# Two linear-attention layers, softmax then convolutional ReLU, over sixteen images

A Trainium2 kernel in raw Bass, and a series of changes to it. Each change is traced through the code, then its result is given.

The kernel takes sixteen 256-channel 64 x 64 images through a softmax linear-attention layer and then a ReLU linear-attention layer that adds convolved queries, keys and values, worked in two pairs per image. The five engines each run their own program in `nc.Block()`, and only hand-written semaphores with running counts order them. Setup splits the query-key-value and convolution weights into float16 high and low parts and stores the layer-two parts in `w1_d` and `wc_d`, from which the sync engine reloads them for every pair. Per image the tensor engine projects chunks of 512 columns into `PS` banks, the scalar engine computes exponentials and copies, and the vector and gpsimd engines do reductions, scaling and residual sums. Buffers such as `CW`, `QM` and the `PS` banks alternate by index, and large tensors such as `RAW`, `KBUF` and `TF` are views of bytes that other phases use.

## The inputs

The reference program's inputs, by name, type and shape:

~~~text
x: float32 [16, 256, 64, 64]
L0_conv_W_qkv: float32 [384, 256]
L0_conv_W_out: float32 [256, 128]
L0_conv_b_out: float32 [256]
L0_conv_g_norm: float32 [256]
L0_conv_g_out: float32 [256]
L1_conv_w_qkv: float32 [768, 256]
L1_conv_w_dw: float32 [768, 1, 5, 5]
L1_conv_w_pw: float32 [96, 8, 8]
L1_conv_w_proj: float32 [256, 512]
L1_conv_bn_gamma: float32 [256]
L1_conv_bn_beta: float32 [256]
L1_conv_bn_mean: float32 [256]
L1_conv_bn_var: float32 [256]
~~~

## The kernel

This version passes the check below. Parts that the changes do not touch are left out, as marked.

~~~python
from contextlib import ExitStack
import math
import numpy as np
import concourse.bass as bass
from concourse import mybir
F32, F16 = mybir.dt.float32, mybir.dt.float16
ALU, ACT = mybir.AluOpType, mybir.ActivationFunctionType
AX = mybir.AxisListType.X
RMAX = bass.bass_isa.ReduceOp.max
IMAGES, CH, H, W = 16, 256, 64, 64
N = H * W
P = 128
KT = CH // P
C = 512
NC = N // C
HALF = N // 2
TP = 124
DU = 9
HEADS0, D0 = 4, 32
HID = HEADS0 * D0
D1 = 8
PAIRS = 2
QUADS = 4
TY = 3
TAPS = 5
RB = 4
EK = 4
NH = 4
NB = H // RB
WP = W + TAPS - 1
GCOL = TAPS * D1 * RB
CONVS = QUADS * TY
SLOTS = CONVS + 2 * TY
WS = 1024.0
XS0, XS1 = 1024.0, 64.0
PROJ = 1.0 / (WS * XS1)
CI, CONE, CG8, CM32, CM8, CMGT, CTS, CSEL = (128 * j for j in range(8))
CSC = CSEL + 32
# ... lines 39 to 53 left out
def bc(ap, shape):
    return ap.broadcast_to(shape)
def two_layers(nc, x, cst, w0t, vecs, woutt, w1t, pwp, dwp, wpd, wpa, out):
    ctx = ExitStack()
    with ctx:
        def sb(name, shape, dt=F32):
            return ctx.enter_context(nc.sbuf_tensor(name, shape, dt))
        def sem(name):
            return ctx.enter_context(nc.semaphore(name))
        w1_d = nc.dram_tensor("w1_split", (PAIRS, P, 2 * KT * TY * P), F16, kind="Internal").ap()
        wc_d = nc.dram_tensor("wc_split", (PAIRS * CONVS, P, 4 * 2 * GCOL), F16, kind="Internal").ap()
        X = sb("X", [P, KT, N])
        XN = sb("XN", [P, NC, 2, KT, C], F16)
        QKV = sb("QKV", [P, TY, 2, RB, NB + 1, WP], F16)
        CT = sb("CT", [P, 2, 4, NB * WP], F16)
        CW = sb("CW", [P, 2, 4, 2, TAPS, 32], F16)
        OK = sb("OK", [P, 2 * C])
        OV = sb("OV", [P, 2 * C])
        OQ = sb("OQ", [P, 2, 2 * C])
        QA = sb("QA", [P, RB, 2 * C])
        KTb = sb("KTb", [P, 2, 4, P])
        VTb = sb("VTb", [P, 2, 4, P + 1])
        DN = sb("DN", [P, 2, C])
        W0 = sb("W0", [P, 2, KT, 3 * HID], F16)
        W1 = sb("W1", [P, 2, KT, TY, P], F16)
        WOUT = sb("WOUT", [P, CH])
        WPD = sb("WPD", [P, PAIRS, CH])
        WPA = sb("WPA", [P, 2, CH])
        CO = sb("CO", [P, CSC + CNUM])
        I16 = sb("I16", [P, P], F16)
        PD = sb("PD", [P, CH])
        PA = sb("PA", [P, CH])
        KVM = sb("KVM", [P, P])
        KVS = sb("KVS", [P, P])
        DM = sb("DM", [P, P])
        DMD = sb("DMD", [P, P])
        KS = sb("KS", [P, 2])
        ST = sb("ST", [P, KT, NC, 6])
        MV = sb("MV", [P, KT, 2])
        G4 = sb("G4", [P, 4, 2])
        RS = sb("RS", [P, KT])
        NBI = sb("NBI", [P, KT])
        VEC = sb("VEC", [P, 10, KT])
        MX = sb("MX", [P, 3, 4])
        KSC = sb("KSC", [P, 1])
        SCA = sb("SCA", [P, 1])
        KMX = sb("KMX", [P, NC])
        KB = sb("KB", [P, 2])
        SK = sb("SK", [P, EK + 2])
        QX = sb("QX", [P, 2, 4, HEADS0])
        QSM = sb("QSM", [P, 2, 4, HEADS0])
        QR = sb("QR", [P, 2, 4, HEADS0])
        flat = QKV[:, :, :, :, :, :].rearrange("p a b c d e -> p (a b c d e)").bitcast(F32)
        KBUF, QS, VT = (flat[:, j * N:(j + 1) * N] for j in range(3))
        EKT = KTb
        ctf = CT[:, :, :, :].rearrange("p a b c -> p (a b c)").bitcast(F32)
        HB = ctf[:, 0:NH * KT * C].rearrange("p (s k n) -> p s k n", s=NH, k=KT)
        qaf = QA[:, :, :].rearrange("p a b -> p (a b)")
        SQ = OQ[:, :, :].rearrange("p s (k n) -> p s k n", k=KT)
        SQS = qaf[:, 2 * C:4 * C].rearrange("p (s n) -> p s n", s=2)
        INV = qaf[:, 4 * C:6 * C].rearrange("p (s n) -> p s n", s=2)
        QM = qaf[:, 6 * C:8 * C].rearrange("p (s n) -> p s n", s=2)
        MM = OV[:, 0:CH]
        SM = OV[:, CH:CH + P]
        QF, FD, QN = (ctf[:, a * C:b * C].rearrange("p (s n) -> p s n", n=C) for a, b in ((0, 3), (3, 5), (5, 7)))
# ... lines 119 to 123 left out
        RAW = xf.bitcast(F32).rearrange("p (c k n) -> p c k n", c=NC, k=KT)
        PW = flat[:, 0:96 * 8]
        DW = flat[:, 1024:1024 + 96 * 20]
        TF = flat[:, 4096:4096 + 2 * 4 * GCOL].rearrange("p (s g n) -> p s g n", s=2, g=4)
        PS = ctx.enter_context(nc.psum_tensor("PS", [P, 8, C], F32))
# ... lines 129 to 131 left out
        def const(j):
            return CO[:, CSC + j:CSC + j + 1]
# ... lines 134 to 165 left out
        def gate(eng, semaphore, value):
            eng.wait_ge(semaphore, value)
            eng.sem_inc(s_gate, 1)
        def slot_steps(n):
            q = n // TY
            steps = {0: [("sel", q - 2, 0), ("trans", q - 1, 0)],
                     1: [("trans", q - 1, 1), ("den", q - 2, 0), ("p", q - 2, 0), ("kv", q - 1, 0)],
                     2: [("den", q - 2, 1), ("kv", q - 1, 1)]}[n % TY]
            steps = [s for s in steps if 0 <= s[1] < QUADS]
            if n == 1:
                steps += [("turn", 0, 0)]
            if n == 2:
                steps += [("weights", 0, 0)]
            if n == CONVS:
                steps += [("q", 0, 0), ("q", 0, 1), ("q", 0, 2)]
            if n == CONVS + 2:
                steps += [("fd", 0, 0), ("fd", 0, 1)]
            return steps
        def rows(ap, b0, nb, t):
            return ap.rearrange("p (b t w) -> p b t w", t=RB, w=W)[:, b0:b0 + nb, t, :]
        def unit(n):
            return n // RB % TY, n % RB, n // (RB * TY)
        def units_of(ty):
            return RB * TY + RB * (ty + 1)
        def half_rows(part, k, half, t):
            return XN[:, half * NC // 2:(half + 1) * NC // 2, part, k, :].rearrange(
                "p c (b t w) -> p c b t w", t=RB, w=W)[:, :, :, t, :]
        def padded(ty, part, b0, nb, t):
            return QKV[:, ty, part, (t + 2) % RB, b0 + (t + 2) // RB:b0 + (t + 2) // RB + nb, 2:2 + W]
        def stretch(ty, part, ci):
            t = ci // DU
            at = (WP + NB * WP - DU * TP if t < 2 else 0) + TP * (ci % DU)
            return QKV[:, ty, part, t, :, :].rearrange("p b w -> p (b w)")[:, at:at + TP]
        HB8 = C // W
        DBANK = (4, 0)
        VBANK = (5, 7)
        @block.sync
        def _(sp):
            ld = [(CO[:, :], cst), (W0F, w0t.rearrange("(k p) n -> p k n", p=P)),
                  (W1F, w1t.rearrange("(k p) n -> p k n", p=P)), (PW, pwp), (DW, dwp), (WOUT[:, :], woutt),
                  (WPD[:, :, :], wpd.rearrange("q p n -> p q n"))]
            ld += [(VEC[:, 0:7, :], vecs)]
            for d, s in ld:
                sp.dma_start(d, s).then_inc(s_load, 16)
            for n in range(PAIRS * CONVS):
                sp.wait_ge(s_low, n + 1)
                sp.dma_start(wc_d[n], CW[:, n % 2, :, :, :, :].rearrange("p g h x m -> p (g h x m)")).then_inc(s_wc[n % 2], 16)
            for q in range(PAIRS):
                sp.wait_ge(s_w1f, q + 1)
                sp.dma_start(w1_d[q], W1S[:, q, :, :, :].rearrange("p h k n -> p (h k n)")).then_inc(s_w1s, 16)
            sp.wait_ge(s_w1s, 16 * PAIRS)
            for m in range(2):
                sp.wait_ge(s_wc[m], 16 * PAIRS * CONVS // 2)
            def raw(img):
                for h in range(2):
                    for k in range(KT):
                        cs = slice(h * NC // 2, (h + 1) * NC // 2)
                        sp.dma_start(RAW[:, cs, k, :],
                                     x_v[img, :, k, h * HALF:(h + 1) * HALF].rearrange("p (c n) -> p c n", n=C)
                                     ).then_inc(s_raw[h], 16)
            def output_weights(pp, pair, q):
                sp.wait_ge(s_p, pp * QUADS + q + 1)
                sp.dma_start(WPA[:, q % 2, :], wpa[pair * QUADS + q]).then_inc(s_wpa[q % 2], 16)
            raw(0)
            with sp.Fori(0, IMAGES) as img:
                for h in range(2):
                    sp.wait_ge(s_out[h], img * 16 + 16)
                    sp.dma_start(X[:, :, h * HALF:(h + 1) * HALF], x_v[img, :, :, h * HALF:(h + 1) * HALF]).then_inc(s_x[h], 16)
                with sp.Fori(0, PAIRS) as pair:
                    pp = img * PAIRS + pair
                    sp.wait_ge(s_pj, pp * TY * NC + 1)
                    sp.dma_start(W1[:, :, :, :, :].rearrange("p h k t n -> p (h k t n)"), w1_d[pair]).then_inc(s_w1, 16)
                    for n in range(CONVS):
                        q, ty = n // TY, n % TY
                        sp.wait_ge(s_conv, pp * CONVS + n + 1)
                        sp.dma_start(CW[:, n % 2, :, :, :, :].rearrange("p g h x m -> p (g h x m)"),
                                     wc_d[pair * CONVS + n]).then_inc(s_cw[n % 2], 16)
                        if q == 0:
                            sp.wait_ge(s_plo, pp * TY * NC + units_of(ty))
                        for g in range(4):
                            src = QKV[32 * q + 8 * g:32 * q + 8 * g + 8, ty, :, :, :, :]
# ... lines 247 to 252 left out
                    output_weights(pp, pair, QUADS - 1)
                sp.wait_ge(s_pj, (img + 1) * PAIRS * TY * NC + 1)
                for h in range(2):
                    for m in range(2):
                        sp.wait_ge(s_qa[h][m], (img + 1) * PAIRS * (QUADS // 2) * 16)
                raw((img + 1) % IMAGES)
                for h in range(2):
                    sp.wait_ge(s_fin, (img * PAIRS + 1) * 2 * NC + (h + 1) * NC + 3)
                    sp.dma_start(out_v[img, :, :, h * HALF:(h + 1) * HALF], X[:, :, h * HALF:(h + 1) * HALF]).then_inc(s_out[h], 16)
            for h in range(2):
                sp.wait_ge(s_out[h], 16 * IMAGES + 16)
                sp.wait_ge(s_raw[h], 16 * KT * (IMAGES + 1))
        @block.gpsimd
        def _(pool):
            pool.wait_ge(s_set, 1)
            pool.partition_all_reduce(MX[:, 1, :], MX[:, 0, :], P, RMAX).then_inc(s_allmax, 1)
            pool.memset(VTb[:, :, :, P:P + 1], 1.0).then_inc(s_one, 1)
            def take_q(pp, c):
                t, bh = c % RB, c // RB
                if c >= 3:
                    pool.wait_ge(s_fd, pp * NC + c - 2)
                    pool.wait_ge(s_fq, pp * NC + c - 2)
                elif c == 0:
                    pool.wait_ge(s_conv, pp * CONVS + CONVS + 2)
                pool.tensor_tensor(QF[:, c % 3, :].rearrange("p (b w) -> p b w", w=W),
                                   padded(2, 0, HB8 * bh, HB8, t), padded(2, 1, HB8 * bh, HB8, t),
                                   ALU.add).then_inc(s_qf, 1)
            def affine(c, s, signal, src):
                for k in range(KT):
                    pool.tensor_scalar(HB[:, s, k, :], src(k, c), RS[:, k:k + 1], NBI[:, k:k + 1],
                                       ALU.mult, ALU.add).then_inc(signal, 1)
# ... lines 284 to 336 left out
        def attend0(act, img, d):
            cols = slice(d * C, (d + 1) * C)
            act.wait_ge(s_kmx, img * NC + d + 1)
            act.activation(KBUF[:, cols], PS[:, 2 + d % 2, :], ACT.Copy).then_inc(s_kc, 1)
            act.wait_ge(s_vp, img * NC + d + 1)
            act.activation(VT[:, cols], PS[:, VBANK[d % 2], :], ACT.Copy, scale=KSC[:, 0:1]).then_inc(s_vc, 1)
            act.wait_ge(s_qsub, img * NC + d + 1)
            act.activation(QM[:, d % 2, :], QM[:, d % 2, :], ACT.Exp, scale=KSC[:, 0:1]).then_inc(s_qe, 1)
        @block.scalar
        def _(act):
# ... lines 347 to 359 left out
            def rstd(count):
                act.wait_ge(s_gvar, count)
                act.activation(RS[:, :], G4[:, 2, :], ACT.Ln, bias=const(E_GN)).then_inc(s_gln, 1)
                act.wait_ge(s_gln, count)
                act.activation(RS[:, :], RS[:, :], ACT.Exp, scale=-0.5).then_inc(s_grs, 1)
            def rms(c, img, ready, ln, inv, used, shift):
                act.wait_ge(ready, img * NC + c + 1)
                if c >= 2:
                    act.wait_ge(used, img * NC + c - 1)
                act.activation(INV[:, c % 2, :], PS[:, c % 2, :], ACT.Ln, bias=const(E_RMS)).then_inc(ln, 1)
                act.wait_ge(ln, img * NC + c + 1)
                act.activation(INV[:, c % 2, :], INV[:, c % 2, :], ACT.Exp, scale=-0.5, bias=const(shift)).then_inc(inv, 1)
            def invert(pp, c):
                act.wait_ge(s_fd, pp * NC + c + 1)
                if c >= 2:
                    act.wait_ge(s_fq, pp * NC + c - 1)
                act.activation(FD[:, c % 2, :], PS[:, 4 + c % 2, :], ACT.Ln, bias=const(E_DEN)).then_inc(s_fln, 1)
                act.wait_ge(s_fln, pp * NC + c + 1)
                act.activation(FD[:, c % 2, :], FD[:, c % 2, :], ACT.Exp, scale=-1.0).then_inc(s_fex, 1)
            rstd(1)
            with act.Fori(0, IMAGES) as img:
                act.wait_ge(s_gn, img * 2 + 1)
                for c in range(-2, NC + 5):
# ... lines 383 to 392 left out
                    if c == NC + 4:
                        for h in range(EK):
                            act.wait_ge(s_kb, img + 1)
                            kh = KBUF[:, h * N // EK:(h + 1) * N // EK]
                            act.activation(kh, kh, ACT.Exp, scale=KSC[:, 0:1], bias=KB[:, 1:2], accum_out=SK[:, h:h + 1]).then_inc(s_ke, 1)
                    if 0 <= c - 5 < NC:
                        act.wait_ge(s_qt, img * NC + c - 4)
# ... lines 400 to 422 left out
                for c in range(NC):
                    act.wait_ge(s_h1, img * 2 * NC + 2 * c + 2)
                    act.activation(XN[:, c, 0, :, :], HB[:, c % NH, :, :], ACT.Copy).then_inc(s_hi1, 1)
                act.wait_ge(s_pad, (img + 1) * TY * RB * 3)
                with act.Fori(0, PAIRS) as pair:
                    pp = img * PAIRS + pair
# ... lines 429 to 433 left out
                    for u in range(DU):
# ... lines 435 to 437 left out
                        act.activation(KTb[0:TP, u % 2, :, :].rearrange("p j m -> p (j m)"), PS[0:TP, DBANK[u % 2], :], ACT.Relu,
                                       scale=MX[0:TP, 1, 1:2]).then_inc(s_dk, 1)
                    for n in range(SLOTS):
                        for what, q, h in slot_steps(n):
# ... lines 442 to 461 left out
                        if n < CONVS and n % TY != 1:
                            q, ty = n // TY, n % TY
                            act.wait_ge(s_conv, pp * CONVS + n + 3)
                            if ty == 0 and q >= 1:
                                act.wait_ge(s_at, pp * 2 * QUADS + 2 * q)
# ... lines 467 to 469 left out
                            act.activation((OK[:, :] if ty == 0 else OQ[:, q % 2, :]).rearrange("p (a b) -> p a b", a=2),
                                           PS[:, 2 * (n % 2):2 * (n % 2) + 2, :], ACT.Relu, scale=SCA[:, 0:1]).then_inc(s_ev[ty], 1)
                    for c in range(2, NC):
                        invert(pp, c)
                rstd(img * 2 + 3)
        @block.vector
        def _(dve):
            V = nc.vector
            chain = [0]
            def link(ins):
                chain[0] += 1
                ins.then_inc(s_setg, 1)
                dve.wait_ge(s_setg, chain[0])
            dve.sem_inc(s_pj, 1)
            dve.sem_inc(s_conv, 2)
            dve.sem_inc(s_p, 2)
            dve.sem_inc(s_fin, 3)
            dve.wait_ge(s_load, 16 * 8)
            for k in range(KT):
                link(V.tensor_scalar(W0F[:, k, :], W0F[:, k, :], VEC[:, 0, k:k + 1], CH ** 0.5, ALU.mult, ALU.mult))
            for j, a in enumerate((W0F, W1F, PW, DW)):
                link(V.tensor_reduce(MX[:, 0, j:j + 1], a if j > 1 else a.rearrange("p k n -> p (k n)"), AX, ALU.max,
                                     apply_absolute_value=True))
# ... lines 493 to 505 left out
            for q in range(PAIRS):
                part = W1F[:, :, q * TY * P:(q + 1) * TY * P]
                link(V.tensor_copy(W1S[:, q, 0, :, :], part))
                V.tensor_tensor(W1S[:, q, 1, :, :], part, W1S[:, q, 0, :, :], ALU.subtract).then_inc(s_w1f, 1)
            dve.wait_ge(s_seta, 3)
            link(V.tensor_tensor(VEC[:, 7, :], VEC[:, 7, :], VEC[:, 3, :], ALU.mult))
            link(V.tensor_tensor(VEC[:, 9, :], VEC[:, 1, :], VEC[:, 2, :], ALU.mult))
            link(V.tensor_tensor(VEC[:, 8, :], VEC[:, 5, :], VEC[:, 7, :], ALU.mult))
            link(V.tensor_tensor(VEC[:, 8, :], VEC[:, 4, :], VEC[:, 8, :], ALU.subtract))
            pwv = PW.rearrange("p (g x o t) -> p g x o t", o=8, x=1, t=1)
            dwv = DW.rearrange("p (g x o t) -> p g x o t", x=TAPS, o=1, t=RB)
            for n in range(PAIRS * CONVS):
                for g in range(4):
                    if n >= 2:
                        dve.wait_ge(s_low, n - 1)
                    V.tensor_tensor(TF[:, n % 2, g, :].rearrange("p (x o t) -> p x o t", x=TAPS, t=RB),
                                    bc(pwv[:, 4 * n + g], [P, TAPS, 8, RB]), bc(dwv[:, 4 * n + g], [P, TAPS, 8, RB]),
                                    ALU.mult).then_inc(s_tw, 1)
                dve.wait_ge(s_hiw, n + 1)
                V.tensor_tensor(CW[:, n % 2, :, 1, :, :].rearrange("p g x m -> p g (x m)"), TF[:, n % 2, :, :],
                                CW[:, n % 2, :, 0, :, :].rearrange("p g x m -> p g (x m)"), ALU.subtract).then_inc(s_low, 1)
            def stats(c, src):
                for k in range(KT):
                    V.bn_stats(ST[:, k, c, :], src(k, c)).then_inc(s_bn, 1)
            def of_raw(k, c):
                return RAW[:, c, k, :]
            def of_x(k, c):
                return X[:, k, c * C:(c + 1) * C]
            LINKS = 7
            def step(ins, value):
                ins.then_inc(s_dchain, 1)
                dve.wait_ge(s_dchain, value)
            def moments(count):
                done = (count - 1) * LINKS
                gate(dve, s_bn, count * KT * NC)
                V.bn_aggr(MV[:, 0, :], ST[:, 0, :, :].rearrange("p a b -> p (a b)")).then_inc(s_dchain, 1)
                step(V.bn_aggr(MV[:, 1, :], ST[:, 1, :, :].rearrange("p a b -> p (a b)")), done + 2)
                step(V.tensor_copy(G4[:, 0, :], MV[:, :, 0]), done + 3)
                step(V.tensor_tensor(G4[:, 1, :], MV[:, :, 0], MV[:, :, 0], ALU.mult), done + 4)
                V.tensor_tensor(G4[:, 1, :], MV[:, :, 1], G4[:, 1, :], ALU.add).then_inc(s_gin, 1)
            def variance(count):
                done = (count - 1) * LINKS + 4
                dve.wait_ge(s_gavg, count)
                step(V.tensor_copy(G4[:, 0:2, :], PS[:, 7, 0:4].rearrange("p (a b) -> p a b", a=2)), done + 1)
                step(V.tensor_tensor(G4[:, 2, :], G4[:, 0, :], G4[:, 0, :], ALU.mult), done + 2)
                V.tensor_tensor(G4[:, 2, :], G4[:, 1, :], G4[:, 2, :], ALU.subtract).then_inc(s_gvar, 1)
            def affine_map(count, scale):
                dve.wait_ge(s_grs, count)
                step(V.tensor_scalar(RS[:, :], RS[:, :], scale, None, ALU.mult), count * LINKS)
                V.scalar_tensor_tensor(out=NBI[:, :], in0=G4[:, 0, :], scalar=-1.0, in1=RS[:, :], op0=ALU.mult,
                                       op1=ALU.mult).then_inc(s_gn, 1)
# ... lines 557 to 562 left out
            affine_map(1, 1.0)
            def relu_q(pp, c):
                dve.wait_ge(s_qf, pp * NC + c + 1)
                V.tensor_scalar(QF[:, c % 3, :], QF[:, c % 3, :], 0.0, MX[:, 1, 1:2], ALU.max, ALU.mult).then_inc(s_qrl, 1)
            def attend1(pp):
                for n in range(TY * NC):
                    ty, t, bh = unit(n)
                    dve.wait_ge(s_phi, pp * TY * NC + n + 1)
                    V.scalar_tensor_tensor(out=padded(ty, 1, HB8 * bh, HB8, t),
                                           in0=PS[:, n % 4, :].rearrange("p (b w) -> p b w", w=W), scalar=PROJ,
                                           in1=padded(ty, 0, HB8 * bh, HB8, t), op0=ALU.mult,
                                           op1=ALU.subtract).then_inc(s_plo, 1)
                for u in range(DU):
                    dve.wait_ge(s_dt, pp * DU + u + 1)
                    if u >= 2:
                        dve.wait_ge(s_dkv, pp * DU + u - 1)
                    V.tensor_scalar(VTb[0:TP, u % 2, :, 0:P], PS[0:TP, DBANK[u % 2] + 1, :].rearrange("p (j m) -> p j m", j=4),
                                    MX[0:TP, 1, 1:2], None, ALU.mult).then_inc(s_dv, 1)
                dve.wait_ge(s_dkv, pp * DU + DU)
                V.tensor_tensor(KVM[:, :], PS[:, 7, 0:P], m8, ALU.mult).then_inc(s_dkm, 1)
                V.tensor_copy(KS[:, 0:1], PS[:, 7, P:P + 1]).then_inc(s_dks, 1)
                dve.wait_ge(s_dks, pp * 2 + 1)
                V.tensor_scalar(DMD[:, :], m8, KS[:, 0:1], None, ALU.mult).then_inc(s_dks, 1)
                for n in range(SLOTS):
                    for what, q, h in slot_steps(n):
                        i = pp * 2 * QUADS + 2 * q + h
                        if what == "trans":
                            dve.wait_ge(s_at, i + 1)
                            if 2 * q + h >= 2:
                                dve.wait_ge(s_akv, i - 1)
                            V.tensor_copy(VTb[:, h, :, 0:P], PS[:, 5, :].rearrange("p (j m) -> p j m", j=4)).then_inc(s_av, 1)
                        if what == "kv" and h == 1:
                            dve.wait_ge(s_akv, i + 1)
                            V.tensor_tensor(KVM[:, :], PS[:, 6, 0:P], mgt, ALU.mult).then_inc(s_kvm, 1)
                            V.tensor_copy(KS[:, 0:1], PS[:, 6, P:P + 1]).then_inc(s_kvm, 1)
                        if what == "sel":
                            j = pp * QUADS + q
                            dve.wait_ge(s_sel, j + 1)
                            V.tensor_copy(KVS[:, 0:32], PS[:, 6, CH:CH + 32]).then_inc(s_kvs, 1)
                            V.tensor_copy(KS[:, 1:2], PS[:, 6, CH + 32:CH + 33]).then_inc(s_kvs, 1)
                            dve.wait_ge(s_kvs, j * 3 + 2)
                            if q >= 1:
                                dve.wait_ge(s_den, pp * 2 * QUADS + 2 * q)
                            V.tensor_scalar(DM[:, :], mgt, KS[:, 1:2], None, ALU.mult).then_inc(s_kvs, 1)
                        if what == "p":
                            dve.wait_ge(s_p, pp * QUADS + q + 3)
                            V.tensor_copy(PA[32 * q:32 * q + 32, :], PS[32 * q:32 * q + 32, 6, CH:2 * CH]).then_inc(s_pa, 1)
                        if what == "turn":
                            dve.wait_ge(s_dtr, pp + 1)
                            V.tensor_copy(KVS[:, :], PS[:, 6, 0:P]).then_inc(s_dkm, 1)
                        if what == "weights":
                            dve.wait_ge(s_dp, pp + 1)
                            V.tensor_copy(PD[:, :], PS[:, 6, CH:2 * CH]).then_inc(s_pd, 1)
                        if what == "q":
                            relu_q(pp, h)
                    if n < CONVS and n % TY == 1:
                        q = n // TY
                        dve.wait_ge(s_conv, pp * CONVS + n + 3)
                        if q >= 1:
                            dve.wait_ge(s_at, pp * 2 * QUADS + 2 * q)
                        V.tensor_scalar(OV[:, :].rearrange("p (a b) -> p a b", a=2), PS[:, 2 * (n % 2):2 * (n % 2) + 2, :],
                                        SCA[:, 0:1], None, ALU.mult).then_inc(s_ev[1], 1)
            STATS = {3: (0,), 4: (1, 2), 5: (3,), 6: (4, 5), 7: (6, 7)}
            def finish(img, pp, last):
                for c in range(1, NC + 2):
# ... lines 628 to 636 left out
                    if d >= 0:
# ... lines 638 to 640 left out
                        for k in range(KT):
                            xs = rows(X[:, k, :], HB8 * bh, HB8, t)
                            V.scalar_tensor_tensor(out=xs, in0=PS[:, 2 * (d % 2) + k, :].rearrange("p (b w) -> p b w", w=W),
                                                   scalar=VEC[:, 7, k:k + 1], in1=xs, op0=ALU.mult, op1=ALU.add).then_inc(s_fin, 1)
                    if last and c in STATS:
                        for e in STATS[c]:
# ... lines 647 to 655 left out
            with dve.Fori(0, IMAGES) as img:
                for c in range(NC + 5):
                    d = c - 3
                    if 0 <= d < NC:
                        dve.wait_ge(s_kp, img * NC + d + 1)
                        V.tensor_reduce(KMX[:, d:d + 1], PS[:, 2 + d % 2, :], AX, ALU.max).then_inc(s_kmx, 1)
                        qv = PS[:, 4, :].rearrange("p (j h d) -> p j h d", j=4, d=D0)
                        dve.wait_ge(s_qp, img * NC + d + 1)
                        V.tensor_reduce(QX[:, d % 2, :, :], qv, AX, ALU.max).then_inc(s_qmx, 1)
                        dve.wait_ge(s_qmx, img * NC + d + 1)
                        if d >= 2:
                            dve.wait_ge(s_qt, img * NC + d - 1)
                        V.tensor_tensor(QM[:, d % 2, :].rearrange("p (j h d) -> p j h d", j=4, d=D0), qv,
                                        bc(QX[:, d % 2, :, :].rearrange("p j (h o) -> p j h o", o=1), [P, 4, HEADS0, D0]),
                                        ALU.subtract).then_inc(s_qsub, 1)
                    if c == NC + 3:
                        dve.wait_ge(s_kmx, img * NC + NC)
                        V.tensor_reduce(KB[:, 0:1], KMX[:, :], AX, ALU.max).then_inc(s_sk, 1)
                        dve.wait_ge(s_sk, img * 3 + 1)
                        dve.wait_ge(s_kc, img * NC + NC)
                        V.scalar_tensor_tensor(out=KB[:, 1:2], in0=KB[:, 0:1], scalar=-1.0, in1=KSC[:, 0:1], op0=ALU.mult,
                                               op1=ALU.mult).then_inc(s_kb, 1)
                    d = c - 4
                    if 0 <= d < NC:
                        qm = QM[:, d % 2, :].rearrange("p (j h d) -> p j h d", j=4, d=D0)
                        dve.wait_ge(s_qe, img * NC + d + 1)
                        V.tensor_reduce(QSM[:, d % 2, :, :], qm, AX, ALU.add).then_inc(s_qsum, 1)
                        dve.wait_ge(s_qsum, img * NC + d + 1)
                        V.reciprocal(QR[:, d % 2, :, :], QSM[:, d % 2, :, :]).then_inc(s_qr, 1)
# ... lines 685 to 687 left out
                    if c < NC:
                        hb = HB[:, c % NH, :, :]
                        dve.wait_ge(s_h, img * 2 * NC + 2 * c + 2)
                        dve.wait_ge(s_inv, img * NC + c + 1)
                        V.tensor_tensor(hb, hb, bc(INV[:, c % 2:c % 2 + 1, :], [P, KT, C]), ALU.mult).then_inc(s_xn, 1)
                    if 1 <= c <= NC:
                        dve.wait_ge(s_hi, img * NC + c)
                        V.tensor_tensor(XN[:, c - 1, 1, :, :], HB[:, (c - 1) % NH, :, :], XN[:, c - 1, 0, :, :], ALU.subtract).then_inc(s_lo, 1)
                for d in range(NC):
                    dve.wait_ge(s_ket, img * NC + d + 1)
                    if d >= 2:
                        dve.wait_ge(s_ctx, img * NC + d - 1)
                    V.tensor_copy(EKT[:, d % 2, :, :].rearrange("p j m -> p (j m)"), PS[:, 2 + d % 2, :]).then_inc(s_ekt, 1)
                dve.wait_ge(s_ke, img * EK + EK)
                V.tensor_reduce(SK[:, EK:EK + 1], SK[:, 0:EK], AX, ALU.add).then_inc(s_sk, 1)
                dve.wait_ge(s_sk, img * 3 + 2)
                V.reciprocal(SK[:, EK + 1:EK + 2], SK[:, EK:EK + 1]).then_inc(s_sk, 1)
                dve.wait_ge(s_ctx, img * NC + NC)
                V.tensor_tensor(SM, PS[:, 7, 0:P], m32, ALU.mult).then_inc(s_sm, 1)
                dve.wait_ge(s_mp, img + 1)
                dve.wait_ge(s_sk, img * 3 + 3)
                V.tensor_scalar(MM, PS[:, 6, 0:CH], SK[:, EK + 1:EK + 2], D0 ** -0.5, ALU.mult, ALU.mult).then_inc(s_mm, 1)
                for c in range(NC + 2):
                    if c < NC:
                        hb = HB[:, c % NH, :, :]
                        dve.wait_ge(s_yb, img * 2 * NC + 2 * c + 2)
                        dve.wait_ge(s_yinv, img * NC + c + 1)
                        V.tensor_tensor(hb, hb, bc(INV[:, c % 2:c % 2 + 1, :], [P, KT, C]), ALU.mult).then_inc(s_yn, 1)
                    if c >= 2:
                        dve.wait_ge(s_x1, img * NC + c - 1)
# ... lines 718 to 721 left out
                for c in range(NC):
                    dve.wait_ge(s_hi1, img * NC + c + 1)
                    V.tensor_tensor(XN[:, c, 1, :, :], HB[:, c % NH, :, :], XN[:, c, 0, :, :], ALU.subtract).then_inc(s_lo1, 1)
                with dve.Fori(0, PAIRS - 1) as pair:
                    attend1(img * PAIRS + pair)
# ... lines 727 to 730 left out
        def _(pe):
            MM_ = nc.tensor.matmul
            SPLIT = ((0, 0), (1, 0), (0, 1))
            def gavg(count):
                pe.wait_ge(s_gin, count)
                MM_(PS[:, 7, 0:4], g8, G4[:, 0:2, :].rearrange("p a b -> p (a b)"), start=True, stop=True).then_inc(s_gavg, 1)
            def total(img, c, ready, signal, used):
                pe.wait_ge(ready, img * NC + c + 1)
                if c >= 2:
                    pe.wait_ge(used, img * NC + c - 1)
                MM_(PS[:, c % 2, :], ones, SQS[:, c % 2, :], start=True, stop=True).then_inc(signal, 1)
            def turn_q(img, d):
                pe.wait_ge(s_qn, img * NC + d + 1)
                if d >= 1:
                    pe.wait_ge(s_qs, img * NC + d)
                for j in range(4):
                    last = nc.tensor.transpose(PS[:, 6, j * P:(j + 1) * P], QM[:, d % 2, j * P:(j + 1) * P], ident)
                last.then_inc(s_qt, 1)
            def project0(img, d):
                pe.wait_ge(s_lo, img * NC + d + 1)
                if d >= 2:
                    pe.wait_ge(s_kmx, img * NC + d - 1)
                    pe.wait_ge(s_kc, img * NC + d - 1)
                i = 0
                for k in range(KT):
# ... lines 756 to 771 left out
            def denominator(pp, c):
                pe.wait_ge(s_qrl, pp * NC + c + 1)
                if c >= 2:
                    pe.wait_ge(s_fln, pp * NC + c - 1)
                else:
                    pe.wait_ge(s_ak, (pp + 1) * 2 * QUADS)
                    pe.wait_ge(s_av, (pp + 1) * 2 * QUADS)
                MM_(PS[:, 4 + c % 2, :], DMD[:, :], QF[:, c % 3, :], start=True, stop=True).then_inc(s_fd, 1)
            def attend1(img, pair):
                pp = img * PAIRS + pair
                pe.wait_ge(s_w1, pp * 16 + 16)
                for n in range(TY * NC):
                    ty, t, bh = unit(n)
                    if n in (0, 2):
                        pe.wait_ge(s_fin, pp * 2 * NC + 1 + n)
                    if n % (RB * TY) == 0:
                        pe.wait_ge(s_lo1, img * NC + (bh + 1) * NC // 2)
                    if n >= 4:
                        pe.wait_ge(s_plo, pp * TY * NC + n - 3)
# ... lines 791 to 820 left out
                for n in range(SLOTS):
                    for what, q, h in slot_steps(n):
# ... lines 823 to 835 left out
                        if what == "kv":
                            pe.wait_ge(s_ak, i + 1)
                            pe.wait_ge(s_av, i + 1)
                            if h == 0:
                                if q >= 1:
                                    pe.wait_ge(s_pa, j4)
                                else:
                                    pe.wait_ge(s_pd, pp + 1)
                            for j in range(4):
                                last = MM_(PS[:, 6, 0:P + 1], KTb[:, h, j, :], VTb[:, h, j, :],
                                           start=(h == 0 and j == 0), stop=(h == 1 and j == 3))
                            last.then_inc(s_akv, 1)
                        if what == "sel":
                            pe.wait_ge(s_kvm, j4 * 2 + 2)
                            MM_(PS[:, 6, CH:CH + 32], KVM[:, :], sel, start=True, stop=True)
                            MM_(PS[:, 6, CH + 32:CH + 33], tsum, KS[:, 0:1], start=True, stop=True).then_inc(s_sel, 1)
                        if what == "p":
                            pe.wait_ge(s_wpa[q % 2], (pp * (QUADS // 2) + q // 2 + 1) * 16)
                            MM_(PS[32 * q:32 * q + 32, 6, CH:2 * CH], KVS[:, 0:32], WPA[:, q % 2, :], start=True,
                                stop=True).then_inc(s_p, 1)
                        if what == "turn":
                            pe.wait_ge(s_dkm, pp * 2 + 1)
                            MM_(PS[:, 6, 0:P], KVM[:, :], ident, start=True, stop=True).then_inc(s_dtr, 1)
                        if what == "weights":
                            pe.wait_ge(s_dkm, pp * 2 + 2)
                            nc.tensor.matmul(PS[:, 6, CH:2 * CH], KVS[:, :], WPD[:, pair, :], start=True, stop=True).then_inc(s_dp, 1)
                        if what == "fd":
                            denominator(pp, h)
# ... lines 864 to 889 left out
            def finish(img, pp, last_pair):
                for c in range(1, NC + 1):
# ... lines 892 to 894 left out
                        gavg(img * 2 + 3)
                    d = c - 1
                    if d >= 0:
                        t, bh = d % RB, d // RB
                        pe.wait_ge(s_fq, pp * NC + d + 1)
                        if d >= 2:
                            pe.wait_ge(s_fin, pp * 2 * NC + 2 * (d - 1) + 3)
                        for k in range(KT):
                            MM_(PS[:, 2 * (d % 2) + k, :], PD[:, k * P:(k + 1) * P], QN[:, d % 2, :], start=True, stop=False)
                        if d % RB == 0:
                            for m in range(2):
                                pe.wait_ge(s_qa[d // RB][m], (pp + 1) * (QUADS // 2) * 16)
                            pe.wait_ge(s_pa, (pp + 1) * QUADS)
                        for k in range(KT):
                            last = MM_(PS[:, 2 * (d % 2) + k, :], PA[:, k * P:(k + 1) * P], QA[:, t, bh * C:(bh + 1) * C],
                                       start=False, stop=True)
                        last.then_inc(s_fo, 1)
            pe.wait_ge(s_load, 16 * 8)
            pe.wait_ge(s_seta, 3)
            pe.wait_ge(s_one, 1)
            gavg(1)
            with pe.Fori(0, IMAGES) as img:
                for c in range(-1, NC + 4):
                    if 0 <= c - 5 < NC:
                        turn_q(img, c - 5)
                    d = c - 2
                    if 0 <= d < NC:
                        project0(img, d)
                    if c + 1 < NC:
                        total(img, c + 1, s_sqs, s_ss, s_ln)
                def turn_k(d):
                    pe.wait_ge(s_ke, img * EK + 1 + d // (NC // EK))
                    if d >= 2:
                        pe.wait_ge(s_ekt, img * NC + d - 1)
                    for j in range(4):
                        at = d * C + j * P
                        last = nc.tensor.transpose(PS[:, 2 + d % 2, j * P:(j + 1) * P], KBUF[:, at:at + P], ident)
                    last.then_inc(s_ket, 1)
                turn_k(0)
                turn_q(img, NC - 1)
                for d in range(NC):
                    if d + 1 < NC:
                        turn_k(d + 1)
                    pe.wait_ge(s_ekt, img * NC + d + 1)
                    for j in range(4):
                        at = d * C + j * P
# ... lines 941 to 944 left out
                pe.wait_ge(s_qs, img * NC + NC)
                MM_(PS[:, 6, 0:CH], SM, WOUT[:, :], start=True, stop=True).then_inc(s_mp, 1)
                pe.wait_ge(s_mm, img + 1)
                for c in range(NC + 1):
# ... lines 949 to 963 left out
def kernel(x, L0_conv_W_qkv, L0_conv_W_out, L0_conv_b_out, L0_conv_g_norm, L0_conv_g_out, L1_conv_w_qkv,
# ... lines 965 to 997 left out
    for name, a in arrays.items():
        a = np.ascontiguousarray(a)
        given["in_" + name] = a
        args.append(nc.dram_tensor("in_" + name, a.shape, mybir.dt.from_np(a.dtype), kind="ExternalInput").ap())
    args.append(nc.dram_tensor("out_y", (IMAGES, CH, N), F32, kind="ExternalOutput").ap())
# ... lines 1003 to 1006 left out
~~~

## The check

Each version is built for the chip and then run in the instruction-level simulator with its race detector on. The run must end, and the outputs must be finite and agree with the reference within bounds. A version can fail by a data race (a PSUM bank conflict among them), a semaphore race, a deadlock, NaN or inf, wrong values, a read of memory that it has not written, or a refusal by the build. The simulator fills memory that was never written with NaN and refuses most reads of bytes that still belong to an earlier tile.

## Change 1, to the kernel above

~~~diff
--- before.py
+++ after.py
@@ -483,7 +483,7 @@
             dve.sem_inc(s_pj, 1)
             dve.sem_inc(s_conv, 2)
             dve.sem_inc(s_p, 2)
-            dve.sem_inc(s_fin, 3)
+            dve.sem_inc(s_fin, 1)
             dve.wait_ge(s_load, 16 * 8)
             for k in range(KT):
                 link(V.tensor_scalar(W0F[:, k, :], W0F[:, k, :], VEC[:, 0, k:k + 1], CH ** 0.5, ALU.mult, ALU.mult))
@@ -566,7 +566,7 @@
                 V.tensor_scalar(QF[:, c % 3, :], QF[:, c % 3, :], 0.0, MX[:, 1, 1:2], ALU.max, ALU.mult).then_inc(s_qrl, 1)
             def attend1(pp):
                 for n in range(TY * NC):
-                    ty, t, bh = unit(n)
+                    ty, t, bh = n // NC, n % RB, n % NC // RB
                     dve.wait_ge(s_phi, pp * TY * NC + n + 1)
                     V.scalar_tensor_tensor(out=padded(ty, 1, HB8 * bh, HB8, t),
                                            in0=PS[:, n % 4, :].rearrange("p (b w) -> p b w", w=W), scalar=PROJ,
@@ -576,7 +576,7 @@
                     dve.wait_ge(s_dt, pp * DU + u + 1)
                     if u >= 2:
                         dve.wait_ge(s_dkv, pp * DU + u - 1)
-                    V.tensor_scalar(VTb[0:TP, u % 2, :, 0:P], PS[0:TP, DBANK[u % 2] + 1, :].rearrange("p (j m) -> p j m", j=4),
+                    V.tensor_scalar(VTb[0:TP, u % 2, :, 0:P], PS[0:TP, 5, :].rearrange("p (j m) -> p j m", j=4),
                                     MX[0:TP, 1, 1:2], None, ALU.mult).then_inc(s_dv, 1)
                 dve.wait_ge(s_dkv, pp * DU + DU)
                 V.tensor_tensor(KVM[:, :], PS[:, 7, 0:P], m8, ALU.mult).then_inc(s_dkm, 1)
~~~

This change lowers the initial `s_fin` increment from 3 to 1, replaces `unit(n)` in the vector engine's `attend1` by a type-major index order, and reads bank 5 for every `u`. Two things are to be checked: whether every wait on `s_fin` in `attend1` and `finish` is still reached, and whether each `(ty, t, bh)` names the unit that the tensor engine put in `PS[:, n % 4, :]`.

`dve.sem_inc(s_fin, 1)` leaves `s_fin` at 1 before any pair runs. In the tensor engine's `attend1`, `pe.wait_ge(s_fin, pp * 2 * NC + 1 + n)` stands at units 0 and 2, so pair 0 asks for 1 and then for 3. The other increments come from the vector engine's `finish`, two per chunk.

The vector engine's pair body begins with `attend1`. It stops at unit 2, whose `PS[:, 2, :]` is never projected; its slot loop would also need `s_akv`, which the tensor engine raises only behind its unit loop. So the tensor engine waits for `finish`, `finish` stands behind the vector `attend1`, and that needs the tensor engine past unit 2. The circle closes with `s_fin` at 1.

`unit(4)` is (1, 0, 0), while the new expression gives (0, 0, 1). The tensor engine still uses `unit(n)`, so bank 0 would be taken for another type's rows. This second fault is met later: units 0 to 3 agree, and the tensor engine stands at unit 2. The reads of bank 5 lie behind the same stop.

Verdict: it deadlocks.

Result: the version deadlocked.

~~~text
DeadlockException: Deadlock detected!
simulate(): machine quiescent with 32 timeline(s) still parked — deadlock:
  core 0 I-1216: parked on SemWait { wait: SyncWait { sync_type: semaphore, id: 174, ant_name: Some("s_pj"), wait_mode: sem_ge_reg, wait_value: None, wait_reg: Some("Activation_tmp_1213") }, receive_overhead_ns: 8 }
  core 0 I-1218: parked on DeviceAcquire { device: Engine { engine: Activation, component: WAIT_STAGE }, role: OTHER, parts: DeviceParts { mask: 65535, mode: 0 } }
  core 0 I-176: parked on SemWait { wait: SyncWait { sync_type: semaphore, id: 176, ant_name: Some("s_plo"), wait_mode: sem_ge_reg, wait_value: None, wait_reg: Some("SP_tmp_173") }, receive_overhead_ns: 0 }
[cut]
~~~

## Change 2, to the kernel above

~~~diff
--- before.py
+++ after.py
@@ -583,6 +583,10 @@
                 V.tensor_copy(KS[:, 0:1], PS[:, 7, P:P + 1]).then_inc(s_dks, 1)
                 dve.wait_ge(s_dks, pp * 2 + 1)
                 V.tensor_scalar(DMD[:, :], m8, KS[:, 0:1], None, ALU.mult).then_inc(s_dks, 1)
+                dve.wait_ge(s_dtr, pp + 1)
+                V.tensor_copy(KVS[:, :], PS[:, 6, 0:P]).then_inc(s_dkm, 1)
+                dve.wait_ge(s_dp, pp + 1)
+                V.tensor_copy(PD[:, :], PS[:, 6, CH:2 * CH]).then_inc(s_pd, 1)
                 for n in range(SLOTS):
                     for what, q, h in slot_steps(n):
                         i = pp * 2 * QUADS + 2 * q + h
@@ -607,12 +611,6 @@
                         if what == "p":
                             dve.wait_ge(s_p, pp * QUADS + q + 3)
                             V.tensor_copy(PA[32 * q:32 * q + 32, :], PS[32 * q:32 * q + 32, 6, CH:2 * CH]).then_inc(s_pa, 1)
-                        if what == "turn":
-                            dve.wait_ge(s_dtr, pp + 1)
-                            V.tensor_copy(KVS[:, :], PS[:, 6, 0:P]).then_inc(s_dkm, 1)
-                        if what == "weights":
-                            dve.wait_ge(s_dp, pp + 1)
-                            V.tensor_copy(PD[:, :], PS[:, 6, CH:2 * CH]).then_inc(s_pd, 1)
                         if what == "q":
                             relu_q(pp, h)
                     if n < CONVS and n % TY == 1:
@@ -668,13 +666,6 @@
                         V.tensor_tensor(QM[:, d % 2, :].rearrange("p (j h d) -> p j h d", j=4, d=D0), qv,
                                         bc(QX[:, d % 2, :, :].rearrange("p j (h o) -> p j h o", o=1), [P, 4, HEADS0, D0]),
                                         ALU.subtract).then_inc(s_qsub, 1)
-                    if c == NC + 3:
-                        dve.wait_ge(s_kmx, img * NC + NC)
-                        V.tensor_reduce(KB[:, 0:1], KMX[:, :], AX, ALU.max).then_inc(s_sk, 1)
-                        dve.wait_ge(s_sk, img * 3 + 1)
-                        dve.wait_ge(s_kc, img * NC + NC)
-                        V.scalar_tensor_tensor(out=KB[:, 1:2], in0=KB[:, 0:1], scalar=-1.0, in1=KSC[:, 0:1], op0=ALU.mult,
-                                               op1=ALU.mult).then_inc(s_kb, 1)
                     d = c - 4
                     if 0 <= d < NC:
                         qm = QM[:, d % 2, :].rearrange("p (j h d) -> p j h d", j=4, d=D0)
@@ -693,6 +684,12 @@
                     if 1 <= c <= NC:
                         dve.wait_ge(s_hi, img * NC + c)
                         V.tensor_tensor(XN[:, c - 1, 1, :, :], HB[:, (c - 1) % NH, :, :], XN[:, c - 1, 0, :, :], ALU.subtract).then_inc(s_lo, 1)
+                dve.wait_ge(s_kmx, img * NC + NC)
+                V.tensor_reduce(KB[:, 0:1], KMX[:, :], AX, ALU.max).then_inc(s_sk, 1)
+                dve.wait_ge(s_sk, img * 3 + 1)
+                dve.wait_ge(s_kc, img * NC + NC)
+                V.scalar_tensor_tensor(out=KB[:, 1:2], in0=KB[:, 0:1], scalar=-1.0, in1=KSC[:, 0:1], op0=ALU.mult,
+                                       op1=ALU.mult).then_inc(s_kb, 1)
                 for d in range(NC):
                     dve.wait_ge(s_ket, img * NC + d + 1)
                     if d >= 2:
~~~

This change moves the vector engine's "turn" and "weights" copies ahead of its slot loop, and its `KB` computation behind the loop over `c`. Two things are to be checked: whether the tensor engine signals `s_dtr` and `s_dp` without needing a vector instruction that now follows those waits, and whether the vector loop over `c` finishes without needing scalar work that waits for `s_kb`.

In slots 0, 1 and 2 every regular step of `slot_steps` has a negative q, so slot 0 is empty, slot 1 holds `turn` and slot 2 holds `weights`. The one vector instruction that the copies overtake is slot 1's write of `OV`. The tensor engine's `turn` needs `s_dkm` at `pp * 2 + 1`, from the `KVM` product ahead of the slots. Its `weights` needs `pp * 2 + 2`, from the `KVS` copy that precedes the wait on `s_dp`. The first `trans` step and the next filling of banks 2 and 3, which the `OV` write reads, belong to slot 3. Both signals therefore arrive without that write.

`KB` needs the eighth `s_kc` of the image, raised in `attend0` for d = 7. The scalar queue is in order, so that call must precede the exponentials waiting for `s_kb`; otherwise the kernel itself could not proceed. The same call raises `s_qe` for d = 7, asking for `s_qsub` from vector pass 10. This is the last scalar signal in the loop's printed waits. `s_sk` keeps its three increments in order.

Verdict: it passes the check.

Result: the version passed the check.

## Change 3, to the kernel above

~~~diff
--- before.py
+++ after.py
@@ -207,15 +207,6 @@
             ld += [(VEC[:, 0:7, :], vecs)]
             for d, s in ld:
                 sp.dma_start(d, s).then_inc(s_load, 16)
-            for n in range(PAIRS * CONVS):
-                sp.wait_ge(s_low, n + 1)
-                sp.dma_start(wc_d[n], CW[:, n % 2, :, :, :, :].rearrange("p g h x m -> p (g h x m)")).then_inc(s_wc[n % 2], 16)
-            for q in range(PAIRS):
-                sp.wait_ge(s_w1f, q + 1)
-                sp.dma_start(w1_d[q], W1S[:, q, :, :, :].rearrange("p h k n -> p (h k n)")).then_inc(s_w1s, 16)
-            sp.wait_ge(s_w1s, 16 * PAIRS)
-            for m in range(2):
-                sp.wait_ge(s_wc[m], 16 * PAIRS * CONVS // 2)
             def raw(img):
                 for h in range(2):
                     for k in range(KT):
@@ -223,10 +214,20 @@
                         sp.dma_start(RAW[:, cs, k, :],
                                      x_v[img, :, k, h * HALF:(h + 1) * HALF].rearrange("p (c n) -> p c n", n=C)
                                      ).then_inc(s_raw[h], 16)
+            for q in range(PAIRS):
+                sp.wait_ge(s_w1f, q + 1)
+                sp.dma_start(w1_d[q], W1S[:, q, :, :, :].rearrange("p h k n -> p (h k n)")).then_inc(s_w1s, 16)
+            sp.wait_ge(s_w1s, 16 * PAIRS)
+            for n in range(PAIRS * CONVS):
+                if n == CONVS:
+                    raw(0)
+                sp.wait_ge(s_low, n + 1)
+                sp.dma_start(wc_d[n], CW[:, n % 2, :, :, :, :].rearrange("p g h x m -> p (g h x m)")).then_inc(s_wc[n % 2], 16)
+            for m in range(2):
+                sp.wait_ge(s_wc[m], 16 * PAIRS * CONVS // 2)
             def output_weights(pp, pair, q):
                 sp.wait_ge(s_p, pp * QUADS + q + 1)
                 sp.dma_start(WPA[:, q % 2, :], wpa[pair * QUADS + q]).then_inc(s_wpa[q % 2], 16)
-            raw(0)
             with sp.Fori(0, IMAGES) as img:
                 for h in range(2):
                     sp.wait_ge(s_out[h], img * 16 + 16)
@@ -514,16 +515,19 @@
             link(V.tensor_tensor(VEC[:, 8, :], VEC[:, 4, :], VEC[:, 8, :], ALU.subtract))
             pwv = PW.rearrange("p (g x o t) -> p g x o t", o=8, x=1, t=1)
             dwv = DW.rearrange("p (g x o t) -> p g x o t", x=TAPS, o=1, t=RB)
-            for n in range(PAIRS * CONVS):
-                for g in range(4):
-                    if n >= 2:
-                        dve.wait_ge(s_low, n - 1)
-                    V.tensor_tensor(TF[:, n % 2, g, :].rearrange("p (x o t) -> p x o t", x=TAPS, t=RB),
-                                    bc(pwv[:, 4 * n + g], [P, TAPS, 8, RB]), bc(dwv[:, 4 * n + g], [P, TAPS, 8, RB]),
-                                    ALU.mult).then_inc(s_tw, 1)
-                dve.wait_ge(s_hiw, n + 1)
-                V.tensor_tensor(CW[:, n % 2, :, 1, :, :].rearrange("p g x m -> p g (x m)"), TF[:, n % 2, :, :],
-                                CW[:, n % 2, :, 0, :, :].rearrange("p g x m -> p g (x m)"), ALU.subtract).then_inc(s_low, 1)
+            for n in range(PAIRS * CONVS + 1):
+                if n < PAIRS * CONVS:
+                    for g in range(4):
+                        if n >= 2:
+                            dve.wait_ge(s_low, n - 1)
+                        V.tensor_tensor(TF[:, n % 2, g, :].rearrange("p (x o t) -> p x o t", x=TAPS, t=RB),
+                                        bc(pwv[:, 4 * n + g], [P, TAPS, 8, RB]), bc(dwv[:, 4 * n + g], [P, TAPS, 8, RB]),
+                                        ALU.mult).then_inc(s_tw, 1)
+                m = n - 1
+                if m >= 0:
+                    dve.wait_ge(s_hiw, m + 1)
+                    V.tensor_tensor(CW[:, m % 2, :, 1, :, :].rearrange("p g x m -> p g (x m)"), TF[:, m % 2, :, :],
+                                    CW[:, m % 2, :, 0, :, :].rearrange("p g x m -> p g (x m)"), ALU.subtract).then_inc(s_low, 1)
             def stats(c, src):
                 for k in range(KT):
                     V.bn_stats(ST[:, k, c, :], src(k, c)).then_inc(s_bn, 1)
~~~

This change stores `w1_d` before `wc_d`, issues `raw(0)` midway through the `wc_d` stores, and delays each vector subtraction into `CW` by one iteration. Two things are to be checked: whether all use of the setup data in bytes that `RAW` covers has finished when `raw(0)` starts, and whether each half of `TF` and `CW` stays intact until its delayed subtraction and store have read it.

`RAW` views `xf`, not `flat`, and fills 32 KiB per partition, the size of `XN`; `PW`, `DW` and `TF` are slices of `flat`, hence of `QKV`, and `CW` is a tensor of its own, so the setup data at stake are `W0F`, `W1F` and `W1S`. Before `raw(0)` the sync engine has waited for `s_w1s` at 32, which means both stores out of `W1S` have landed, and for `s_low` at 12. The subtraction behind that count follows every `W0F`, `W1F` and `W1S` instruction printed for the vector engine, and `dve.wait_ge(s_seta, 3)`. The Trainium skill's PSUM page calls the VectorE queue strict FIFO. Their use has ended.

Iteration n fills `TF[:, n % 2]` after `s_low` reaches n - 1, which is the subtraction of n - 2, issued one iteration earlier. The subtraction of m = n - 1 reads the other half, refilled only after `s_low` reaches n. The 25 iterations give 24 subtractions. Store n waits for `s_low` at n + 1, so both parts of its `CW` half are complete. The wait on `s_hiw` at m + 1 still precedes each write to part 1; it is the only printed guard that can keep this write behind the store of m - 2, and it is the same as in the kernel above.

Verdict: it passes the check.

Result: the version passed the check.

## Change 4, to the kernel above

~~~diff
--- before.py
+++ after.py
@@ -898,7 +898,7 @@
                         t, bh = d % RB, d // RB
                         pe.wait_ge(s_fq, pp * NC + d + 1)
                         if d >= 2:
-                            pe.wait_ge(s_fin, pp * 2 * NC + 2 * (d - 1) + 3)
+                            pe.wait_ge(s_fin, pp * 2 * NC + 2 * (d - 1) + 1)
                         for k in range(KT):
                             MM_(PS[:, 2 * (d % 2) + k, :], PD[:, k * P:(k + 1) * P], QN[:, d % 2, :], start=True, stop=False)
                         if d % RB == 0:
@@ -914,7 +914,7 @@
             pe.wait_ge(s_one, 1)
             gavg(1)
             with pe.Fori(0, IMAGES) as img:
-                for c in range(-1, NC + 4):
+                for c in range(-1, NC + 5):
                     if 0 <= c - 5 < NC:
                         turn_q(img, c - 5)
                     d = c - 2
@@ -923,7 +923,7 @@
                     if c + 1 < NC:
                         total(img, c + 1, s_sqs, s_ss, s_ln)
                 def turn_k(d):
-                    pe.wait_ge(s_ke, img * EK + 1 + d // (NC // EK))
+                    pe.wait_ge(s_ke, img * 2 + 1 + d // (NC // 2))
                     if d >= 2:
                         pe.wait_ge(s_ekt, img * NC + d - 1)
                     for j in range(4):
@@ -931,7 +931,6 @@
                         last = nc.tensor.transpose(PS[:, 2 + d % 2, j * P:(j + 1) * P], KBUF[:, at:at + P], ident)
                     last.then_inc(s_ket, 1)
                 turn_k(0)
-                turn_q(img, NC - 1)
                 for d in range(NC):
                     if d + 1 < NC:
                         turn_k(d + 1)
~~~

This change lowers the `s_fin` threshold in the tensor engine's `finish` by two, moves the last `turn_q` ahead of `turn_k(0)`, and makes `turn_k` count `s_ke` by two per image. Two things are to be checked: whether the `s_ke` wait covers the exponentials of the `KBUF` columns that `turn_k` reads, and whether both `PS` banks have been read when `finish` overwrites them.

The scalar engine raises `s_ke` four times per image, once per quarter, and quarter h covers `KBUF` columns 1024h to 1024h + 1023. `turn_k(d)` reads 512 columns from 512d, so chunks 2 and 3 need the second exponential. The new wait, `img * 2 + 1 + d // (NC // 2)`, asks for 1 at d = 0 to 3 in image 0.

`turn_k(2)` therefore passes after the first exponential. Its other wait, `s_ekt` at 1, counts only the vector copy of chunk 0, and that copy waits for `s_ket`. The earlier `turn_q` waits for `s_qn` and `s_qs`, not for `s_ke`. The transpose of columns 1024 to 1535 is unordered with the in-place `ACT.Exp` of the second quarter: a data race on `KBUF`.

In `finish`, `s_fin` starts at 3 and each chunk adds two. Chunk 2 refills banks 0 and 1 and now asks for 3, which is met before the vector engine has read chunk 0 there. The wait on `s_fq` before the refill still covers that read, so this is no second fault; it would also come later, since `finish` belongs to the second layer.

Verdict: it fails with a data race.

Result: the version failed with a data race.

~~~text
RaceCondition: Single-core race (core 0)
READ(QKV) without proper synchronization with prior op WRITE(QKV) which is Activation instruction #102, but this READ is only synchronized with Activation instructions through #101.
Prior Instruction I-1052 : ACT Activation wait:S[s_kb]>=R[Activation_tmp_1047] out=[dt.float32@QKV_set+1024:[[13872, 128], [1, 1024]], dt.float32@SK_set+1:[[6, 128], [1, 1]]] in=[dt.float32@QKV_set+1024:[[13872, 128], [1, 1024]], dt.float32@KB_set+1:[[2, 128], [1, 1]], dt.float32@KSC_set:[[1, 128], [1, 1]], 0] func=ActivationFunctionType.Exp  update:S[s_ke]++1
[cut]
~~~
